# Two-layer block: bidirectional Mamba with FFN, latent attention with mixture of experts

A Trainium2 kernel in raw Bass, and a series of changes to it. Each change is traced through the code, then its result is given.

The five engine programs first load all weights once and transpose some of them, then each runs its own `Fori` loop over the `B` sequences. SP and ScalarE issue the DMAs, TensorE forms products into eight PSUM tensors, VectorE and ScalarE evacuate and transform them, and Pool takes elementwise products, sums and differences between SBUF tiles. The bank for each named product is chosen by `use(name)`, which rotates over `NBANK = 3` tensors, and `claim` waits for the earlier user of that bank. Order between engines comes from semaphores: those in `PER` count up by a fixed amount in each pass, so `waiter` asks for `b * PER[name] + k`. `chainer` makes an engine wait for the completion of one of its own instructions.

## The inputs

The reference program's inputs, by name, type and shape:

~~~text
L0_attn_x: float32 [8, 512, 128]
L0_attn_fw_Win: float32 [128, 512]
L0_attn_fw_convw: float32 [256, 4]
L0_attn_fw_convb: float32 [256]
L0_attn_fw_Wx: float32 [256, 40]
L0_attn_fw_Wdt: float32 [8, 256]
L0_attn_fw_bdt: float32 [256]
L0_attn_fw_Alog: float32 [256, 16]
L0_attn_fw_D: float32 [256]
L0_attn_fw_Wout: float32 [256, 128]
L0_attn_bw_Win: float32 [128, 512]
L0_attn_bw_convw: float32 [256, 4]
L0_attn_bw_convb: float32 [256]
L0_attn_bw_Wx: float32 [256, 40]
L0_attn_bw_Wdt: float32 [8, 256]
L0_attn_bw_bdt: float32 [256]
L0_attn_bw_Alog: float32 [256, 16]
L0_attn_bw_D: float32 [256]
L0_attn_bw_Wout: float32 [256, 128]
L0_attn_fwn_w: float32 [128]
L0_attn_fwn_b: float32 [128]
L0_attn_fin_w: float32 [128]
L0_attn_fin_b: float32 [128]
L0_attn_ff_W1: float32 [128, 256]
L0_attn_ff_b1: float32 [256]
L0_attn_ff_W2: float32 [256, 128]
L0_attn_ff_b2: float32 [128]
L0_ffn_w1_w: float32 [512, 128]
L0_ffn_w1_s: float32 [512]
L0_ffn_w2_w: float32 [512, 128]
L0_ffn_w2_s: float32 [512]
L0_ffn_h1_w: float32 [512, 512]
L0_ffn_h1_s: float32 [512]
L0_ffn_h2_w: float32 [512, 512]
L0_ffn_h2_s: float32 [512]
L0_ffn_w3_w: float32 [128, 512]
L0_ffn_w3_s: float32 [128]
L1_attn_wq: float32 [128, 1024]
L1_attn_wk_down: float32 [128, 64]
L1_attn_wv_down: float32 [128, 64]
L1_attn_wk_up: float32 [32, 128]
L1_attn_wv_up: float32 [32, 128]
L1_attn_wo: float32 [1024, 128]
L1_ffn_w_gate: float32 [128, 8]
L1_ffn_w1: float32 [8, 128, 256]
L1_ffn_w3: float32 [8, 128, 256]
L1_ffn_w2: float32 [8, 256, 128]
~~~

## The kernel

This version passes the check below. Parts that the changes do not touch are left out, as marked.

~~~python
from contextlib import ExitStack
import numpy as np
import concourse.bass as bass
from concourse import mybir
F32 = mybir.dt.float32
BF16 = mybir.dt.bfloat16
U32 = mybir.dt.uint32
ALU = mybir.AluOpType
ACT = mybir.ActivationFunctionType
AX = mybir.AxisListType
P = 128
T = 512
TT = T // P
D = 128
DI = 256
NH = DI // P
S = 16
R = 8
CU = P // S
NJ = 32 // CU
KC = 4
NU = NH * 16
HID = 512
NC = HID // P
HEADS, KV, LAT = 8, 2, 32
REP = HEADS // KV
E, EH = 8, 256
EPS = 1e-5
SMALL = 0.008
MASKED = -3.0e38
C_ID, C_CEN, C_MEAN, C_RED, C_MASK, C_LT, C_SEL = 0, 128, 256, 384, 512, 640, 704
C_END = C_SEL + NJ * P
def constants():
# ... lines 34 to 38 left out
    for j in range(NJ):
        for part in range(3):
            c[part * 32 + CU * j + p // S, C_SEL + j * P + p] = 1.0
        c[p, C_RED + j * 32 + CU * j + p // S] = 1.0
    c[:, C_MASK:C_MASK + P] = np.where(p[None, :] > p[:, None], MASKED, 0.0)
    c[:, C_LT:C_LT + E * E] = np.tril(np.ones((E, E)), -1).reshape(-1)
    return c
PER = dict(
    x_in=16, stacked=16 * 48, stored=16,
    full=0, dt_full=64, du_full=64, y_red=16, att=32,
    xT=1, xTr=1, xi=4, z=4, conv=2, u=2, dtin=2, brep=2, crep=2, absd=4, rpos=4, expd=4, third=4, logd=4,
    series=4, dt=4, du=4, hi=4, res=4, mid=4, lo=4,
    dA=64, dbu=64, scan=64, hc=64, yskip=4, gated=4, resid=5, sq=6, rstd=6, norm=6,
    y=1, relu=2, x1=1, a1=4, h0=4, g1=4, g2=4,
    qT=2, kT=2, vlat=1, smax=32, pexp=32, rz=32, pn=32, pt=32, yT=2,
    x3=1, lg=1, gmax=1, gexp=1, gates=1, ea=16, eh=16, eo=8, acc=8, mv=1, trs=1, outn=1,
)
def stack_uses():
    uses = [("xT", "xT", 1)]
    for d in range(2):
        uses += [(f"xi{d}{h}", "xi", 2 * d + h + 1) for h in range(NH)]
        uses += [(f"z{d}{h}", "z", 2 * d + h + 1) for h in range(NH)]
    for d in range(2):
        uses += [(f"dtin{d}", "dtin", d + 1), (f"B{d}", "brep", d + 1), (f"C{d}", "crep", d + 1)]
    uses += [(f"dtp{hf}", "rpos", hf + 1) for hf in range(2 * NH)]
    def norm(n):
        return [(f"cen{n}", "norm", n + 1), (f"var{n}", "rstd", n + 1)]
    for d in range(2):
        uses += [(f"mo{d}", "resid", d + 1)] + norm(d)
# ... lines 68 to 88 left out
USES = stack_uses()
USE = {name: i for i, (name, _, _) in enumerate(USES)}
PER["full"] = len(USES)
NBANK = 3
STEP2, STEP3 = (4, 6, 8, 10), (20, 22, 24, 26)
ACT_LINKS, DVE_LINKS = 7, 25
def two_layer_kernel(nc, a, out):
    B = a["x"].shape[0]
    with ExitStack() as ctx:
        def sb(name, shape, dt=F32):
            return ctx.enter_context(nc.sbuf_tensor("sb_" + name, shape, dt))
        def psum(name):
            return ctx.enter_context(nc.psum_tensor("ps_" + name, [P, T], F32))
        ps_dt = [psum(f"dt{i}") for i in range(2)]
        ps_du = [psum(f"du{i}") for i in range(2)]
        ps_y = psum("y")
        bank = [psum(f"g{i}") for i in range(NBANK)]
        const = sb("const", [P, C_SEL])
        ident = const[:, C_ID:C_ID + P]
        center = const[:, C_CEN:C_CEN + P]
        mean = const[:, C_MEAN:C_MEAN + P]
        sel = sb("sel", [P, NJ, P], BF16)
        identb = sb("identb", [P, P], BF16)
        maskb = sb("maskb", [P, P], BF16)
        lower = const[:, C_LT:C_LT + E * E].rearrange("p (e j) -> p e j", e=E)
        eps = sb("eps", [P, 1])
        one = sb("one", [P, 1])
        mhalf = sb("mhalf", [P, 1])
        tick = sb("tick", [P, 1])
        win = [sb(f"win{d}", [P, 2 * DI]) for d in range(2)]
        convw = [sb(f"convw{d}", [P, NH, KC]) for d in range(2)]
        cols = [sb(f"cols{d}", [P, 3, NH]) for d in range(2)]
        wx = [sb(f"wx{d}", [P, NH, R + 2 * S]) for d in range(2)]
        wbc = [sb(f"wbc{d}", [P, NH, 2, P]) for d in range(2)]
        wdt = sb("wdt", [32 + R, DI])
        A = [sb(f"A{d}", [P, NU]) for d in range(2)]
        wout = [sb(f"wout{d}", [P, NH, D]) for d in range(2)]
        nrm = sb("nrm", [P, 4])
        fb = sb("fb", [P, 3])
# ... lines 128 to 216 left out
        lnv4 = sb("lnv4", [P, TT])
        rst4 = sb("rst4", [P, TT])
        otok = lnv[:].rearrange("p (n d) -> p n d", n=TT)
        sem = {n: ctx.enter_context(nc.semaphore(n)) for n in PER}
        w_in = ctx.enter_context(nc.semaphore("w_in"))
        w_tp = ctx.enter_context(nc.semaphore("w_tp"))
        w_cp = ctx.enter_context(nc.semaphore("w_cp"))
        w_set = ctx.enter_context(nc.semaphore("w_set"))
        w_exp = ctx.enter_context(nc.semaphore("w_exp"))
        act_seq = ctx.enter_context(nc.semaphore("act_seq"))
        dve_seq = ctx.enter_context(nc.semaphore("dve_seq"))
        block = ctx.enter_context(nc.Block())
        all_banks = [*ps_dt, *ps_du, ps_y, *bank]
        def use(name):
            return bank[USE[name] % NBANK]
        def waiter(eng, b):
            def wait(name, k):
                eng.wait_ge(sem[name], b * PER[name] + k)
            return wait
        def chainer(eng, semaphore, b, per):
            n = [0]
            def link(ins):
                n[0] += 1
                assert n[0] <= per
                ins.then_inc(semaphore, 1)
                eng.wait_ge(semaphore, b * per + n[0])
            return link, n
        def turned():
            yield from (("alog", d) for d in range(2))
            yield from (("w1", 0), ("w2", 0))
            yield from (("h1", c) for c in range(NC))
            yield from (("h2", c) for c in range(NC))
            yield from (("w3", 0), ("wq", 0), ("wq", 1), ("wup", 0), ("wqk", 0), ("wvo", 0), ("wvo", 1))
        TURNED = list(turned())
        TURN = {x: i for i, x in enumerate(TURNED)}
        W_LOADS = 55
        @block.sync
        def _(sp):
            loads = [(const[:], a["const"][:, 0:C_SEL]), (raw[:, 3584:4096], a["const"][:, C_SEL:C_END])]
            for d, pre in enumerate(("fw", "bw")):
                loads += [
                    (win[d][:], a[f"{pre}_Win"]),
                    (convw[d][:], a[f"{pre}_convw"].rearrange("(h p) k -> p h k", p=P)),
                    (wx[d][:], a[f"{pre}_Wx"].rearrange("(h p) k -> p h k", p=P)),
                    (wdt[32 * d:32 * d + R, :], a[f"{pre}_Wdt"]),
                    (alog[d], a[f"{pre}_Alog"].rearrange("(g c) s -> g (c s)", c=CU)),
                    (wout[d][:], a[f"{pre}_Wout"].rearrange("(h p) n -> p h n", p=P))]
                loads += [(cols[d][:, i, :], a[f"{pre}_{v}"].rearrange("(h p) -> p h", p=P))
                          for i, v in enumerate(("convb", "bdt", "D"))]
            loads += [(raw1, a["w1_w"].rearrange("(c p) i -> p c i", p=P)),
                      (raw2, a["w2_w"].rearrange("(c p) i -> p c i", p=P)),
                      (rawh1, a["h1_w"].rearrange("(c p) i -> p c i", p=P)),
                      (rawh2, a["h2_w"].rearrange("(c p) i -> p c i", p=P)),
                      (raw3, a["w3_w"]),
                      (wq, a["wq"]), (wup[:, 0, :], a["wk_up"]), (wup[:, 1, :], a["wv_up"]),
                      (wo, a["wo"].rearrange("(h p) n -> p h n", p=P)),
                      (wkd[:], a["wk_down"].rearrange("p (k l) -> p k l", k=KV)),
                      (wvd[:], a["wv_down"]), (wgate[:], a["w_gate"])]
            loads += [(nrm[:, i:i + 1], a[v].rearrange("(p o) -> p o", o=1))
                      for i, v in enumerate(("fwn_w", "fwn_b", "fin_w", "fin_b"))]
            loads += [(fb[:, 0:2], a["ff_b1"].rearrange("(h p) -> p h", p=P)),
                      (fb[:, 2:3], a["ff_b2"].rearrange("(p o) -> p o", o=1)),
                      (ffw1[:], a["ff_W1"]),
                      (ffw2[:], a["ff_W2"].rearrange("(h p) n -> p h n", p=P))]
            loads += [(sc[:, i, :], a[v].rearrange("(c p) -> p c", p=P))
                      for i, v in enumerate(("w1_s", "w2_s", "h1_s", "h2_s"))]
            loads += [(s3[:], a["w3_s"].rearrange("(p o) -> p o", o=1)),
                      (ew1[:], a["ew1"].rearrange("e p h -> p e h")),
                      (ew3[:], a["ew3"].rearrange("e p h -> p e h"))]
            loads += [(ew2[:, e, :, :], a["ew2"][e].rearrange("(c p) n -> p c n", p=P)) for e in range(E)]
            assert len(loads) == W_LOADS, len(loads)
            with nc.allow_non_contiguous_dma(reason="per-channel vectors, once"):
                for dst, src in loads:
                    sp.dma_start(dst, src).then_inc(w_in, 16)
            with sp.Fori(0, B) as b:
                for hf in range(2 * NH):
                    cut = b * PER["lo"] + hf + 1
                    spread = b * PER["du_full"] + max(16 * (hf - 1), 0)
                    sp.compute_val(cut)
                    sp.compute_val(spread)
                    sp.wait_ge(sem["lo"], cut)
                    sp.wait_ge(sem["du_full"], spread)
                    for part in range(3):
                        for q in range(4):
                            sp.dma_start(stk[32 * part:32 * part + 32, hf % 2, :, q, :],
                                         parts[32 * q:32 * q + 32, part, :, :]
                                         ).then_inc(sem["stacked"], 16)
        @block.tensor
        def _(pe):
            pe.wait_ge(w_in, 16 * W_LOADS)
            pe.wait_ge(w_set, 3)
            for i, (kind, c) in enumerate(TURNED):
                o = all_banks[i % 8]
                if i >= 8:
                    pe.wait_ge(w_cp, i - 7)
                if kind == "alog":
                    pe.wait_ge(w_exp, c + 1)
                    ins = pe.transpose(o[:, 0:NU], alog[c], ident[0:NU, 0:NU])
                elif kind in ("w1", "w2"):
                    src = raw1 if kind == "w1" else raw2
                    for k in range(NC):
                        ins = pe.transpose(o[:, k * P:(k + 1) * P], src[:, k, :], ident)
                elif kind in ("h1", "h2"):
                    src = rawh1 if kind == "h1" else rawh2
                    for k in range(NC):
                        ins = pe.transpose(o[:, k * P:(k + 1) * P], src[:, k, c * P:(c + 1) * P], ident)
# ... lines 323 to 343 left out
            with pe.Fori(0, B) as b:
                wait = waiter(pe, b)
                def claim(name):
                    i = USE[name]
                    if i < NBANK:
                        wait(USES[i - NBANK][1], 0)
                    else:
                        wait(*USES[i - NBANK][1:])
                    return use(name)
                def done(ins):
                    ins.then_inc(sem["full"], 1)
                def product(name, lhs, rhs, rows=slice(0, P)):
                    o = claim(name)
                    for i, (l, r) in enumerate(zip(lhs, rhs)):
                        ins = pe.matmul(o[rows, :], l, r, start=(i == 0), stop=(i == len(lhs) - 1))
                    done(ins)
                o = claim("xT")
                wait("x_in", 16)
                for n in range(TT):
                    ins = pe.transpose(o[:, n * P:(n + 1) * P], xtok[:, n, :], ident)
                done(ins)
                for d in range(2):
                    wait("xT" if d == 0 else "xTr", 1)
                    src = xT if d == 0 else xTr
                    for h in range(NH):
# ... lines 369 to 378 left out
                def dt_product(hf):
                    d, h = divmod(hf, NH)
                    wait("dtin", d + 1)
                    rows = slice(32 * d, 32 * d + R)
                    product(f"dtp{hf}", [wdt[rows, h * P:(h + 1) * P]], [dtin[rows, :]])
                dt_product(0)
                dt_product(1)
                def spread(n):
                    d, m = divmod(n, NU)
                    half, j, q = m // 16, m % 16 // 4, m % 4
                    if n % 16 == 0:
                        wait("stacked", 16 * 12 * (n // 16 + 1))
                    wait("scan", max(n - 1, 0))
                    pe.matmul(ps_dt[n % 2][:], sel[0:96, j, :], stk[0:96, half, 0, q, :],
                              start=True, stop=True).then_inc(sem["dt_full"], 1)
                    wait("dbu", max(n - 1, 0))
                    pe.matmul(ps_du[n % 2][:], sel[0:96, j, :], stk[0:96, half, 1, q, :],
                              start=True, stop=True).then_inc(sem["du_full"], 1)
                def reduce(k):
                    hf, j = divmod(k, 4)
# ... lines 399 to 416 left out
                def norm(n, src_sem, k):
                    wait(src_sem, k)
                    product(f"cen{n}", [center], [res[:]])
                    wait("sq", n + 1)
                    product(f"var{n}", [mean], [sq[:]])
# ... lines 422 to 458 left out
                def head(i):
                    return i // (REP * TT), i // TT % REP, i % TT
                def scores(i):
                    k, r, t = head(i)
                    o = claim(f"s{i}")
                    if t == 0 and r == 0:
                        wait("qT", k + 1)
                        wait("kT", k + 1)
                    rows = slice(LAT * r, LAT * (r + 1))
                    pe.matmul(o[:, 0:(t + 1) * P], qT[rows, k, t * P:(t + 1) * P], kT[rows, k, 0:(t + 1) * P],
                              start=True, stop=False)
                    done(pe.matmul(o[:, t * P:(t + 1) * P], identb[:], maskb[:], start=False, stop=True))
                def turn(i):
                    t = head(i)[2]
                    o = claim(f"t{i}")
                    wait("pn", i + 1)
                    for j in range(t + 1):
                        ins = pe.transpose(o[:, j * P:(j + 1) * P], pn[:, i % 2, j * P:(j + 1) * P], ident)
                    done(ins)
# ... lines 478 to 510 left out
                def down(e):
                    o = claim(f"eo{e}")
                    wait("eh", 2 * e + 2)
                    for n in range(TT):
                        for c in range(2):
                            ins = pe.matmul(o[:, n * D:(n + 1) * D], eh[:, e % 2, c, n * P:(n + 1) * P],
                                            ew2[:, e, c, :], start=(c == 0), stop=(c == 1))
                    done(ins)
                for e in range(E):
                    for c in range(2):
                        product(f"ea{e}{c}", [ew1[:, e, c * P:(c + 1) * P]], [xn[:, 2, :]])
                        product(f"eb{e}{c}", [ew3[:, e, c * P:(c + 1) * P]], [xn[:, 2, :]])
                    down(e)
        @block.scalar
        def _(act):
            act.wait_ge(w_in, 16 * W_LOADS)
            for d in range(2):
                act.activation(alog[d], alog[d], ACT.Exp).then_inc(w_exp, 1)
            act.wait_ge(w_set, 3)
            with act.Fori(0, B) as b:
                wait = waiter(act, b)
                link, links = chainer(act, act_seq, b, ACT_LINKS)
                def full(name):
                    wait("full", USE[name] + 1)
                    return use(name)
                wait("xT", 0)
                act.dma_start(xtok[:], a["x"][bass.ds(b, 1)].rearrange("o (n p) d -> p (o n) d", p=P)
                              ).then_inc(sem["x_in"], 16)
                act.activation(xT[:], full("xT")[:], ACT.Copy).then_inc(sem["xT"], 1)
                for d in range(2):
                    wait("conv", d)
                    for h in range(NH):
                        act.activation(xpad[:, h, KC - 1:], full(f"xi{d}{h}")[:], ACT.Copy
                                       ).then_inc(sem["xi"], 1)
                    for h in range(NH):
                        act.activation(sz[d][:, h, :], full(f"z{d}{h}")[:], ACT.Silu).then_inc(sem["z"], 1)
                    wait("conv", d + 1)
                    act.activation(u[d][:], u[d][:], ACT.Silu).then_inc(sem["u"], 1)
                for d in range(2):
                    act.activation(brep[d][:], full(f"B{d}")[:], ACT.Copy).then_inc(sem["brep"], 1)
                    act.activation(crep[d][:], full(f"C{d}")[:], ACT.Copy).then_inc(sem["crep"], 1)
                def dt_step(hf, k):
                    d, h = divmod(hf, NH)
                    if k == 0:
                        wait("dt", hf)
                        act.activation(tlog[:], full(f"dtp{hf}")[:], ACT.Abs, bias=cols[d][:, 1, h:h + 1]
                                       ).then_inc(sem["absd"], 1)
                        wait("absd", hf + 1)
                        act.activation(texp[:], tlog[:], ACT.Exp, scale=-1.0).then_inc(sem["expd"], 1)
                        wait("expd", hf + 1)
                        act.activation(tser[:], texp[:], ACT.Identity, scale=1.0 / 3.0, bias=mhalf[:, 0:1]
                                       ).then_inc(sem["third"], 1)
                        act.activation(tlog[:], texp[:], ACT.Ln, bias=one[:, 0:1]).then_inc(sem["logd"], 1)
                    elif k == 2:
                        wait("du", hf + 1)
                        wait("stacked", 16 * 12 * hf)
                        act.activation(parts[:, 0, :, :], dd[:], ACT.Copy).then_inc(sem["hi"], 1)
                    elif k == 3:
                        wait("res", hf + 1)
                        act.activation(parts[:, 1, :, :], dres[:], ACT.Copy).then_inc(sem["mid"], 1)
                for hf in range(2):
                    for k in range(4):
                        dt_step(hf, k)
                for n in range(2 * NU):
# ... lines 575 to 580 left out
                    wait("dt_full", n + 1)
                    act.activation(ps_dt[n % 2][:], ps_dt[n % 2][:], ACT.Exp, scale=A[d][:, g:g + 1]
                                   ).then_inc(sem["dA"], 1)
                def norm(n):
                    act.activation(sq[:], full(f"cen{n}")[:], ACT.Square).then_inc(sem["sq"], 1)
                    link(act.activation(lnv[:], full(f"var{n}")[:], ACT.Ln, bias=eps[:, 0:1]))
                    act.activation(rstd[:], lnv[:], ACT.Exp, scale=-0.5).then_inc(sem["rstd"], 1)
                norm(0)
                norm(1)
# ... lines 590 to 611 left out
                for i in range(HEADS * TT + 1):
                    if i < HEADS * TT:
                        w = (i % TT + 1) * P
                        wait("smax", i + 1)
                        if i >= 2:
                            wait("pn", i - 1)
                        act.activation(pexp[:, i % 2, 0:w], use(f"s{i}")[:, 0:w], ACT.Exp,
                                       bias=nmax[:, i:i + 1], accum_out=zsum[:, i:i + 1]
                                       ).then_inc(sem["pexp"], 1)
                    if i >= 1:
                        k = i - 1
# ... lines 623 to 628 left out
                wait("gmax", 1)
                act.activation(lexp[:], lsh[:], ACT.Exp).then_inc(sem["gexp"], 1)
                for i in range(2 * E):
                    if i >= 2:
                        wait("eh", i - 1)
                    act.activation(ea[:, i % 2, :], full(f"ea{i // 2}{i % 2}")[:], ACT.Silu).then_inc(sem["ea"], 1)
                wait("mv", 1)
                link(act.activation(lnv4[:], mv[:, :, 1], ACT.Ln, bias=eps[:, 0:1]))
                act.activation(rst4[:], lnv4[:], ACT.Exp, scale=-0.5).then_inc(sem["trs"], 1)
                wait("outn", 1)
                act.dma_start(out[bass.ds(b, 1)].rearrange("o (n p) d -> p (o n) d", p=P), otok
                              ).then_inc(sem["stored"], 16)
            act.wait_ge(sem["stored"], 16 * B)
            assert links[0] == ACT_LINKS, links
        @block.vector
        def _(dve):
            dve.memset(eps[:], EPS)
            dve.memset(mhalf[:], -0.5)
            dve.memset(one[:], 1.0).then_inc(w_set, 1)
            dve.wait_ge(w_in, 16 * W_LOADS)
            dve.tensor_copy(sel[:], raw[:, 3584:4096].rearrange("p (j m) -> p j m", j=NJ))
            dve.tensor_copy(identb[:], ident)
            dve.tensor_copy(maskb[:], const[:, C_MASK:C_MASK + P])
            for d in range(2):
                for w in range(2):
                    cut = wx[d][:, :, R + S * w:R + S * (w + 1)]
                    for h in range(NH):
                        dve.tensor_copy(wbc[d][:, h, w, :].rearrange("p (c s) -> p c s", c=CU),
                                        cut[:, h, :].unsqueeze(1).broadcast_to([P, CU, S]))
            for k in range(KV):
                dve.tensor_copy(wkrep[:, k, :, :], wkd[:, k, :].unsqueeze(1).broadcast_to([P, REP, LAT]))
            dve.tensor_scalar(fwb2[:], nrm[:, 1:2], 2.0, None, ALU.mult).then_inc(w_set, 1)
            for i, (kind, c) in enumerate(TURNED):
                o = all_banks[i % 8]
                dve.wait_ge(w_tp, i + 1)
                if kind == "alog":
                    ins = dve.tensor_scalar(A[c][:], o[:, 0:NU], -1.0, None, ALU.mult)
                else:
                    dst, n = {"w1": (w1T[:], HID), "w2": (w2T[:], HID), "h1": (h1T[:, c, :], HID),
                              "h2": (h2T[:, c, :], HID), "w3": (w3T[:].rearrange("p c n -> p (c n)"), HID),
# ... lines 669 to 674 left out
            with dve.Fori(0, B) as b:
                wait = waiter(dve, b)
                link, links = chainer(dve, dve_seq, b, DVE_LINKS)
                def full(name):
                    wait("full", USE[name] + 1)
                    return use(name)
                wait("xT", 1)
                dve.tensor_copy(xTr[:, ::-1], xT[:]).then_inc(sem["xTr"], 1)
                for d in range(2):
                    wait("xi", 2 * d + 2)
                    for k in range(KC):
                        for h in range(NH):
# ... lines 687 to 690 left out
                            else:
                                ins = dve.scalar_tensor_tensor(u[d][:, h, :], x_k, convw[d][:, h, k:k + 1],
                                                               u[d][:, h, :], ALU.mult, ALU.add)
                        if k < KC - 1:
                            link(ins)
                    ins.then_inc(sem["conv"], 1)
                for d in range(2):
                    dve.tensor_copy(dtin[32 * d:32 * d + R, :], full(f"dtin{d}")[32 * d:32 * d + R, :]).then_inc(sem["dtin"], 1)
                def dt_step(hf, k):
                    d, h = divmod(hf, NH)
                    if k == 0:
                        wait("absd", hf + 1)
                        dve.tensor_scalar(tpos[:], use(f"dtp{hf}")[:], cols[d][:, 1, h:h + 1], 0.0,
                                          ALU.add, ALU.max).then_inc(sem["rpos"], 1)
                        wait("expd", hf + 1)
                        dve.tensor_scalar(tsel[:], texp[:], SMALL, None, ALU.is_gt)
                    elif k == 1:
                        wait("series", hf + 1)
                        link(dve.scalar_tensor_tensor(tser[:], tser[:], 1.0, texp[:], ALU.add, ALU.mult))
                        wait("logd", hf + 1)
                        dve.memset(tick[:], 0.0)
                        link(dve.copy_predicated(tser[:], tsel[:], tlog[:]))
                        wait("lo", hf)
                        dve.tensor_tensor(dd[:, 0, :], tser[:], tpos[:], ALU.add).then_inc(sem["dt"], 1)
                        wait("dt", hf + 1)
                        dve.tensor_tensor(dd[:, 1, :], dd[:, 0, :], u[d][:, h, :], ALU.mult
                                          ).then_inc(sem["du"], 1)
                for hf in range(2):
                    for k in range(2):
                        dt_step(hf, k)
                def drive(n):
                    wait("du_full", n + 1)
                    dve.tensor_tensor(dbu[:, n % 3, :], ps_du[n % 2][:], brep[n // NU][:], ALU.mult
                                      ).then_inc(sem["dbu"], 1)
                def scan(n):
                    wait("dbu", n + 1)
                    wait("dA", n + 1)
                    wait("hc", max(n - 2, 0))
                    dve.tensor_tensor_scan(hst[:, n % 3, :], ps_dt[n % 2][:], dbu[:, n % 3, :], 0.0,
                                           ALU.mult, ALU.add).then_inc(sem["scan"], 1)
                def gate(hf):
                    d, h = divmod(hf, NH)
                    wait("y_red", 4 * hf + 4)
                    dve.scalar_tensor_tensor(yg[:], u[d][:, h, :], cols[d][:, 2, h:h + 1], ps_y[:],
                                             ALU.mult, ALU.add).then_inc(sem["yskip"], 1)
                    wait("yskip", hf + 1)
                    o = gT[d][:, h, :] if d == 0 else gT[d][:, h, ::-1]
                    dve.tensor_tensor(o, yg[:], sz[d][:, h, :], ALU.mult).then_inc(sem["gated"], 1)
                for n in range(2 * NU + 1):
                    for hf, steps in ((2, STEP2), (3, STEP3)):
# ... lines 741 to 749 left out
                def scaled(n, dst):
                    wait("rstd", n + 1)
                    return dve.tensor_tensor(dst, use(f"cen{n}")[:], rstd[:], ALU.mult).then_inc(sem["norm"], 1)
                for d in range(2):
                    dve.tensor_tensor(res[:], full(f"mo{d}")[:], xT[:], ALU.add).then_inc(sem["resid"], 1)
                    scaled(d, nf[:, d, :])
                wait("norm", 2)
# ... lines 757 to 764 left out
                link(dve.tensor_scalar(nf[:, 1, :], nf[:, 0, :], nrm[:, 2:3], nrm[:, 3:4], ALU.mult, ALU.add))
                dve.tensor_tensor(res[:], nf[:, 1, :], xT[:], ALU.add).then_inc(sem["x1"], 1)
                scaled(3, xn[:, 0, :])
                for c in range(NC):
                    wait("a1", c + 1)
                    dve.scalar_tensor_tensor(h0[:, c, :], full(f"b{c}")[:], sc[:, 1, c:c + 1], a1[:, c % 2, :],
                                             ALU.mult, ALU.mult).then_inc(sem["h0"], 1)
                wait("norm", 4)
                dve.scalar_tensor_tensor(res[:], full("fo")[:], s3[:, 0:1], xn[:, 0, :], ALU.mult, ALU.add
# ... lines 774 to 777 left out
                for i in range(HEADS * TT + 1):
# ... lines 779 to 782 left out
                    if i >= 1:
                        wait("pexp", i)
                        dve.reciprocal(rz[:, i - 1:i], zsum[:, i - 1:i]).then_inc(sem["rz"], 1)
                    if i == REP * TT + 2 or i == HEADS * TT:
                        k = 0 if i < HEADS * TT else 1
                        wait("att", REP * TT * (k + 1))
                        dve.tensor_copy(yT[:, k, :], ps_y[:]).then_inc(sem["yT"], 1)
                wait("norm", 5)
                dve.tensor_tensor(res[:], full("ao")[:], xn[:, 1, :], ALU.add).then_inc(sem["resid"], 1)
                scaled(5, xn[:, 2, :])
                dve.tensor_copy(lg[:].rearrange("p n e -> p (n e)"), full("lg")[:, 0:TT * E]).then_inc(sem["lg"], 1)
# ... lines 794 to 813 left out
                for e in range(E):
                    for c in range(2):
                        i = 2 * e + c
                        wait("ea", i + 1)
                        if c == 0 and e >= 2:
                            wait("full", USE[f"eo{e - 2}"] + 1)
                        dve.tensor_tensor(eh[:, e % 2, c, :], full(f"eb{e}{c}")[:], ea[:, i % 2, :], ALU.mult
                                          ).then_inc(sem["eh"], 1)
                    if e >= 2:
                        wait("acc", e - 1)
                    gate_e = gates[:, :, e:e + 1].broadcast_to([P, TT, D])
                    dve.tensor_tensor(gy[:, e % 2, :, :], full(f"eo{e}")[:].rearrange("p (n d) -> p n d", n=TT),
                                      gate_e, ALU.mult).then_inc(sem["eo"], 1)
                wait("acc", E)
                for n in range(TT):
                    ins = dve.bn_stats(stats[:, n, :], acc[:, n, :])
                link(ins)
                dve.memset(tick[:], 0.0)
                for n in range(TT):
                    ins = dve.bn_aggr(mv[:, n, :], stats[:, n, :])
                ins.then_inc(sem["mv"], 1)
                wait("stored", 0)
                wait("trs", 1)
                for n in range(TT):
                    ins = dve.tensor_scalar(otok[:, n, :], acc[:, n, :], mv[:, n, 0:1], rst4[:, n:n + 1],
                                            ALU.subtract, ALU.mult)
                ins.then_inc(sem["outn"], 1)
            assert links[0] == DVE_LINKS, links
        @block.gpsimd
        def _(pool):
            pool.memset(xpad[:, :, 0:KC - 1], 0.0).then_inc(w_set, 1)
            with pool.Fori(0, B) as b:
                wait = waiter(pool, b)
                def dt_step(hf, k):
                    if k == 0:
                        wait("third", hf + 1)
                        pool.tensor_tensor(tser[:], tser[:], texp[:], ALU.mult).then_inc(sem["series"], 1)
                    elif k == 2:
                        wait("hi", hf + 1)
                        pool.tensor_tensor(dres[:], dd[:], parts[:, 0, :, :], ALU.subtract
                                           ).then_inc(sem["res"], 1)
                    elif k == 3:
                        wait("mid", hf + 1)
                        pool.tensor_tensor(parts[:, 2, :, :], dres[:], parts[:, 1, :, :], ALU.subtract
                                           ).then_inc(sem["lo"], 1)
                for hf in range(2):
                    for k in range(4):
                        dt_step(hf, k)
                for n in range(2 * NU):
                    for hf, steps in ((2, STEP2), (3, STEP3)):
                        if n in steps:
                            dt_step(hf, steps.index(n))
                    wait("scan", n + 1)
                    wait("y_red", max((n - 8) // 4 + 1, 0))
                    pool.tensor_tensor(hc[:, n % 8, :], hst[:, n % 3, :], crep[n // NU][:], ALU.mult
                                       ).then_inc(sem["hc"], 1)
                for i in range(HEADS * TT):
                    w = (i % TT + 1) * P
                    wait("rz", i + 1)
                    if i >= 2:
                        wait("full", USE[f"t{i - 2}"] + 1)
                    pool.tensor_tensor(pn[:, i % 2, 0:w], pexp[:, i % 2, 0:w],
                                       rz[:, i:i + 1].broadcast_to([P, w]), ALU.mult).then_inc(sem["pn"], 1)
                for e in range(E):
                    if e == 0:
                        wait("x3", 1)
                    else:
                        wait("acc", e)
                    wait("eo", e + 1)
                    pool.tensor_tensor(acc, gy[:, e % 2, :, :], x3 if e == 0 else acc, ALU.add
                                       ).then_inc(sem["acc"], 1)
_PRE = {"L0_attn_": "", "L0_ffn_": "", "L1_attn_": "", "L1_ffn_": ""}
def _short(name):
    for pre in _PRE:
        if name.startswith(pre):
            short = name[len(pre):]
            return "e" + short if pre == "L1_ffn_" and short in ("w1", "w2", "w3") else short
    return name
def kernel(**inputs):
    import numpy as _np
# ... lines 894 to 898 left out
    for name, value in list(inputs.items()) + [("const", constants())]:
# ... lines 900 to 902 left out
        args[_short(name)] = nc.dram_tensor(key, v.shape, _mybir.dt.from_np(v.dtype), kind="ExternalInput").ap()
    shape = inputs["L0_attn_x"].shape
    out = nc.dram_tensor("out_dram", shape, F32, kind="ExternalOutput").ap()
# ... lines 906 to 909 left out
~~~

## The check

Each version is built for the chip and then run in the instruction-level simulator with its race detector on. The run must end, and the outputs must be finite and agree with the reference within bounds. A version can fail by a data race (a PSUM bank conflict among them), a semaphore race, a deadlock, NaN or inf, wrong values, a read of memory that it has not written, or a refusal by the build. The simulator fills memory that was never written with NaN and refuses most reads of bytes that still belong to an earlier tile.

## Change 1, to the kernel above

~~~diff
--- before.py
+++ after.py
@@ -708,7 +708,6 @@
                         wait("series", hf + 1)
                         link(dve.scalar_tensor_tensor(tser[:], tser[:], 1.0, texp[:], ALU.add, ALU.mult))
                         wait("logd", hf + 1)
-                        dve.memset(tick[:], 0.0)
                         link(dve.copy_predicated(tser[:], tsel[:], tlog[:]))
                         wait("lo", hf)
                         dve.tensor_tensor(dd[:, 0, :], tser[:], tpos[:], ALU.add).then_inc(sem["dt"], 1)
@@ -828,7 +827,6 @@
                 for n in range(TT):
                     ins = dve.bn_stats(stats[:, n, :], acc[:, n, :])
                 link(ins)
-                dve.memset(tick[:], 0.0)
                 for n in range(TT):
                     ins = dve.bn_aggr(mv[:, n, :], stats[:, n, :])
                 ins.then_inc(sem["mv"], 1)
~~~

The change removes the two `dve.memset(tick[:], 0.0)` instructions, one ahead of `copy_predicated` in `dt_step` and one ahead of the `bn_aggr` loop. Two things are to be checked: whether the remaining waits complete the writes of `tsel`, `tser` and `tlog` before `copy_predicated` reads them, and whether the `dve_seq` wait after the last `bn_stats` covers all `TT` slices of `stats` that `bn_aggr` reads.

In `dt_step` at `k == 0`, DVE writes `tsel` with no increment. At `k == 1` it runs `scalar_tensor_tensor` into `tser` through `link`, which adds 1 to `dve_seq` and makes DVE wait for that count. `copy_predicated` comes after this, and after `wait("logd", hf + 1)`, which ScalarE's `Ln` into `tlog` raises. `tser` and `tlog` are therefore covered by completion waits. Between the write of `tsel` and its read stand a whole DVE instruction and the wait on its completion, and DVE's queue is strict FIFO, so that wait covers the earlier write of `tsel` too.

The `TT = 4` `bn_stats` instructions write slices 0 to 3 of `stats`, and only the last goes through `link`. DVE's queue is strict FIFO, so the `link` wait on the last `bn_stats` covers the earlier writes of slices 0, 1 and 2 as well as that of slice 3. All four `bn_aggr` stand behind that wait.

Neither `memset` was linked, so `DVE_LINKS` still matches, and no printed line reads `tick`.

Verdict: it passes the check.

Result: the version passed the check.

## Change 2, to the kernel above

~~~diff
--- before.py
+++ after.py
@@ -229,9 +229,11 @@
         all_banks = [*ps_dt, *ps_du, ps_y, *bank]
         def use(name):
             return bank[USE[name] % NBANK]
+        def first(name):
+            return 16 if name in ("x_in", "stacked", "stored") else 1
         def waiter(eng, b):
             def wait(name, k):
-                eng.wait_ge(sem[name], b * PER[name] + k)
+                eng.wait_ge(sem[name], b * PER[name] + k + first(name))
             return wait
         def chainer(eng, semaphore, b, per):
             n = [0]
@@ -285,13 +287,15 @@
                       (ew3[:], a["ew3"].rearrange("e p h -> p e h"))]
             loads += [(ew2[:, e, :, :], a["ew2"][e].rearrange("(c p) n -> p c n", p=P)) for e in range(E)]
             assert len(loads) == W_LOADS, len(loads)
+            for name in PER:
+                sp.sem_inc(sem[name], first(name))
             with nc.allow_non_contiguous_dma(reason="per-channel vectors, once"):
                 for dst, src in loads:
                     sp.dma_start(dst, src).then_inc(w_in, 16)
             with sp.Fori(0, B) as b:
                 for hf in range(2 * NH):
-                    cut = b * PER["lo"] + hf + 1
-                    spread = b * PER["du_full"] + max(16 * (hf - 1), 0)
+                    cut = b * PER["lo"] + hf + 1 + first("lo")
+                    spread = b * PER["du_full"] + max(16 * (hf - 1), 0) + first("du_full")
                     sp.compute_val(cut)
                     sp.compute_val(spread)
                     sp.wait_ge(sem["lo"], cut)
~~~

The change starts every semaphore in `PER` at `first(name)` through `sp.sem_inc` and adds that amount in `waiter` and in SP's `cut` and `spread`. Two things are to be checked: whether each `sem_inc` is ordered before any other engine or DMA increments that semaphore, and whether every wait on a `PER` semaphore outside `waiter`, `act.wait_ge(sem["stored"], 16 * B)` included, demands the count its data needs.

SP runs every `sem_inc` before its first load. Before their loops PE, ScalarE and DVE pass `wait_ge(w_in, 16 * W_LOADS)`, which needs all 55 loads, so their increments of `PER` semaphores follow. Pool's first such increment is `series`, behind a wait that demands 2 on `third`: one from SP and one from ScalarE. `x_in` and `stored` DMAs are issued inside ScalarE's loop, and `stacked` DMAs later on SP. The starting values are ordered.

`waiter`, `cut` and `spread` all add `first(name)`. The line `act.wait_ge(sem["stored"], 16 * B)` does not. `stored` starts at 16 and each of the `B` stores adds 16, so its final count is `16 * B + 16`. With only `B - 1` stores landed it already reads `16 + 16 * (B - 1)`, which is `16 * B`, and ScalarE's wait passes.

DVE's `wait("stored", 0)` in the last pass asks for `16 * (B - 1) + 16`, the same number, and also covers only `B - 1` stores. The program can therefore end with the last store of `otok` unawaited by any engine.

Verdict: it fails with a semaphore race.

Result: the version failed with a semaphore race.

~~~text
SemaphoreRace: The program ends on core 0 but no engine of the core is ordered after these semaphore increments. Wait for each on core 0 before the program ends (a plain Pool drain also waits for Pool's own DMAs):
  semaphore $102 stored: Activation (I-2723) (incremented it to 144)
~~~

## Change 3, to the kernel above

~~~diff
--- before.py
+++ after.py
@@ -249,7 +249,7 @@
             yield from (("w3", 0), ("wq", 0), ("wq", 1), ("wup", 0), ("wqk", 0), ("wvo", 0), ("wvo", 1))
         TURNED = list(turned())
         TURN = {x: i for i, x in enumerate(TURNED)}
-        W_LOADS = 55
+        W_LOADS = 48
         @block.sync
         def _(sp):
             loads = [(const[:], a["const"][:, 0:C_SEL]), (raw[:, 3584:4096], a["const"][:, C_SEL:C_END])]
@@ -282,8 +282,8 @@
                       for i, v in enumerate(("w1_s", "w2_s", "h1_s", "h2_s"))]
             loads += [(s3[:], a["w3_s"].rearrange("(p o) -> p o", o=1)),
                       (ew1[:], a["ew1"].rearrange("e p h -> p e h")),
-                      (ew3[:], a["ew3"].rearrange("e p h -> p e h"))]
-            loads += [(ew2[:, e, :, :], a["ew2"][e].rearrange("(c p) n -> p c n", p=P)) for e in range(E)]
+                      (ew3[:], a["ew3"].rearrange("e p h -> p e h")),
+                      (ew2[:], a["ew2"].rearrange("e (c p) n -> p e c n", p=P))]
             assert len(loads) == W_LOADS, len(loads)
             with nc.allow_non_contiguous_dma(reason="per-channel vectors, once"):
                 for dst, src in loads:
~~~

The change replaces the eight per-expert loads of `ew2` with one DMA over the whole tensor and lowers `W_LOADS` from 55 to 48. Two things are to be checked: whether the `p e c n` source view forms an access pattern one DMA can carry and fills `ew2` in the order `down` reads, and whether `16 * W_LOADS` on `w_in` still means that all loads have landed.

For one expert, `a["ew2"][e]` holds 256 rows of 128 values. In the view `e (c p) n -> p e c n` the step of `c` is 128 * 128 = 16384 elements and that of `e` is 32768, twice as much, so `e` and `c` walk one regular sequence of 16 blocks. Dim 0 of the destination is the 128 partitions, and the last dim is a contiguous run of 128 elements. That gives 128 * 16 = 2048 runs over 16 engines, 128 each, far below the 65,535 per engine that the Trainium skill's DMA page allows. Row `c * P + p` of expert `e` lands at `ew2[p, e, c, :]`, which is what `down` reads as `ew2[:, e, c, :]` against chunk `c` of `eh`.

The entries of `loads` are 2 + 18 + 12 + 4 + 4 + 4 = 44, then `s3`, `ew1`, `ew3` and `ew2`: 48, so the assert holds. Each adds 16, a total of 768, and PE, ScalarE and DVE all wait for `16 * W_LOADS` = 768. That value is reached only when every load has landed.

Verdict: it passes the check.

Result: the version passed the check.

## Change 4, to the kernel above

~~~diff
--- before.py
+++ after.py
@@ -229,9 +229,11 @@
         all_banks = [*ps_dt, *ps_du, ps_y, *bank]
         def use(name):
             return bank[USE[name] % NBANK]
+        def first(name):
+            return 16 if name in ("x_in", "stacked", "stored") else 1
         def waiter(eng, b):
             def wait(name, k):
-                eng.wait_ge(sem[name], b * PER[name] + k)
+                eng.wait_ge(sem[name], b * PER[name] + k + first(name))
             return wait
         def chainer(eng, semaphore, b, per):
             n = [0]
@@ -285,13 +287,15 @@
                       (ew3[:], a["ew3"].rearrange("e p h -> p e h"))]
             loads += [(ew2[:, e, :, :], a["ew2"][e].rearrange("(c p) n -> p c n", p=P)) for e in range(E)]
             assert len(loads) == W_LOADS, len(loads)
+            for name in PER:
+                sp.sem_inc(sem[name], first(name))
             with nc.allow_non_contiguous_dma(reason="per-channel vectors, once"):
                 for dst, src in loads:
                     sp.dma_start(dst, src).then_inc(w_in, 16)
             with sp.Fori(0, B) as b:
                 for hf in range(2 * NH):
-                    cut = b * PER["lo"] + hf + 1
-                    spread = b * PER["du_full"] + max(16 * (hf - 1), 0)
+                    cut = b * PER["lo"] + hf + 1 + first("lo")
+                    spread = b * PER["du_full"] + max(16 * (hf - 1), 0) + first("du_full")
                     sp.compute_val(cut)
                     sp.compute_val(spread)
                     sp.wait_ge(sem["lo"], cut)
@@ -638,7 +642,7 @@
                 wait("outn", 1)
                 act.dma_start(out[bass.ds(b, 1)].rearrange("o (n p) d -> p (o n) d", p=P), otok
                               ).then_inc(sem["stored"], 16)
-            act.wait_ge(sem["stored"], 16 * B)
+            act.wait_ge(sem["stored"], 16 * B + first("stored"))
             assert links[0] == ACT_LINKS, links
         @block.vector
         def _(dve):
~~~

The change starts every `PER` semaphore at `first(name)` through `sp.sem_inc` and adds that amount in `waiter`, in SP's `cut` and `spread`, and in the final wait on `stored`. Two things are to be checked: whether each `sem_inc` is ordered before other increments of its semaphore, those by DMAs on `x_in`, `stacked` and `stored` included, and whether every wait on a `PER` semaphore carries the matching offset.

The loop of `sp.sem_inc` stands ahead of every load in SP's program. Before their loops PE, ScalarE and DVE wait for `16 * W_LOADS` = 880 on `w_in`, which those loads raise, so their increments of `PER` semaphores come afterwards. ScalarE issues the `x_in` and `stored` DMAs inside its loop, behind that wait, and SP issues `stacked` itself, later in its own program. Pool's first `PER` increment is `series`; the wait ahead of it asks for 2 on `third`, one from SP and one from ScalarE. Every starting value is thus in place first.

`waiter` adds `first(name)` to all waits made through it, so `wait("xT", 0)` in pass 0 asks for 1, which `sem_inc` supplies. `x_in` in pass 0 asks for 32, the 16 at the start and the 16 of the load. `cut` and `spread` each carry their 1.

`stored` ends at 16 + `16 * B`, and the last wait asks for exactly that, so all `B` stores are awaited. The Trainium skill's DMA page asks for a DMA semaphore to be 0 at its first DMA use; `x_in`, `stacked` and `stored` stand at 16 instead, a whole DMA's increment, and each printed wait on them counts those 16 as well, so none passes early. `act_seq`, `dve_seq` and the `w_` semaphores are not in `PER` and keep their zero start.

Verdict: it passes the check.

Result: the version passed the check.
